# Transposed one-hots of the edge sweep: built in layer 0, kept in DRAM, and loaded again by layers 1 and 2

A Trainium2 kernel in raw Bass, reviewed for correctness before it was run.

## The reference

~~~python
import numpy as np
import jax
import jax.numpy as jnp
def _softmax(x, axis=-1):
    return jax.nn.softmax(x, axis=axis)
def _gelu(x):
    return jax.nn.gelu(x, approximate=True)
def _silu(x):
    return jax.nn.silu(x)
def _sigmoid(x):
    return jax.nn.sigmoid(x)
def _layernorm(x, axis=-1, eps=1e-05):
    m = jnp.mean(x, axis=axis, keepdims=True)
    v = jnp.var(x, axis=axis, keepdims=True)
    return (x - m) / jnp.sqrt(v + eps)
def _scatter_add(tgt, idx, src, axis=0):
    return tgt.at[idx].add(src)
def _segment_sum(src, seg, n):
    return jax.ops.segment_sum(src, seg, n)
kernel_name = 'mk_gnn_ffn_d1_gnn_r16_6a6ccc'
def setup_inputs(seed: int=0):
    np.random.seed(seed)
    _w = jnp.asarray
    def _rec_inputs():
        import jax
        import jax.numpy as jnp
        _gk = jax.random.key(seed)
        x = -0.000364 + 1 * jax.random.normal(jax.random.fold_in(_gk, 1), (3125, 768), jnp.float32)
        src = jax.random.randint(jax.random.fold_in(_gk, 2), (50000,), 0, 3125, jnp.int32)
        dst = jax.random.randint(jax.random.fold_in(_gk, 3), (50000,), 0, 3125, jnp.int32)
        _o = jnp.argsort(dst, stable=True)
        src = src[_o]
        dst = dst[_o]
        return (x, src, dst)
    x, src, dst = _rec_inputs()
    def _L0_gnn_setup():
        import jax, jax.numpy as jnp
        import numpy as np
        N_NODES = 1250
        N_EDGES = 6250
        D_IN = 768
        NEG_SLOPE = 0.2
        def _gat_layer(x, W, attn_l, attn_r, bias, src, dst, num_heads, head_dim, use_elu):
            N = x.shape[0]
            z = (x @ W).reshape(N, num_heads, head_dim)
            el = jnp.sum(z * attn_l, axis=-1)
            er = jnp.sum(z * attn_r, axis=-1)
            e = jax.nn.leaky_relu(el[src] + er[dst], NEG_SLOPE)
            m = jax.ops.segment_max(e, dst, num_segments=N)
            ex = jnp.exp(e - m[dst])
            denom = jax.ops.segment_sum(ex, dst, num_segments=N)
            alpha = ex / denom[dst]
            msg = alpha[:, :, None] * z[src]
            out = jax.ops.segment_sum(msg, dst, num_segments=N)
            out = out + z
            out = out + bias.reshape(1, num_heads, head_dim)
            if use_elu:
                out = jax.nn.elu(out)
            return out.reshape(N, num_heads * head_dim)
        key = jax.random.key(seed)
        ks = jax.random.split(key, 16)
        node_features = jax.random.normal(ks[0], (N_NODES, D_IN), dtype=jnp.float32)
        src = jax.random.randint(ks[1], (N_EDGES,), 0, N_NODES)
        dst = jax.random.randint(ks[2], (N_EDGES,), 0, N_NODES)
        s = 1.0 / np.sqrt(D_IN)
        inp = {'node_features': node_features, 'src': src, 'dst': dst}
        heads = [(12, 64), (12, 64), (1, 768)]
        for i, (H, D) in enumerate(heads):
            inp[f'W{i}'] = jax.random.normal(ks[3 + 4 * i], (D_IN, H * D), dtype=jnp.float32) * s
            inp[f'al{i}'] = jax.random.normal(ks[4 + 4 * i], (H, D), dtype=jnp.float32) * s
            inp[f'ar{i}'] = jax.random.normal(ks[5 + 4 * i], (H, D), dtype=jnp.float32) * s
            inp[f'b{i}'] = jnp.zeros((H * D,), dtype=jnp.float32)
        return inp
    _L0_gnn_all = _L0_gnn_setup()
    _L0_gnn_in = {k: v for k, v in _L0_gnn_all.items() if k in ('W0', 'al0', 'ar0', 'b0', 'W1', 'al1', 'ar1', 'b1', 'W2', 'al2', 'ar2', 'b2')}
    del _L0_gnn_all
    def _L0_ffn_setup():
        import jax, jax.numpy as jnp
        import numpy as np
        B, S, H, F, E, TOP_K = (4, 128, 768, 192, 8, 2)
        key = jax.random.key(seed)
        ks = jax.random.split(key, 6)
        x = jax.random.normal(ks[0], (B, S, H), dtype=jnp.float32)
        Wr = jax.random.normal(ks[1], (E, H), dtype=jnp.float32) * 0.02
        Wi = jax.random.normal(ks[2], (E, F, H), dtype=jnp.float32) * 0.02
        bi = jnp.zeros((E, F), dtype=jnp.float32)
        Wo = jax.random.normal(ks[3], (E, H, F), dtype=jnp.float32) * 0.02
        bo = jnp.zeros((E, H), dtype=jnp.float32)
        return {'x': x, 'Wr': Wr, 'Wi': Wi, 'bi': bi, 'Wo': Wo, 'bo': bo}
    _L0_ffn_all = _L0_ffn_setup()
    _L0_ffn_in = {k: v for k, v in _L0_ffn_all.items() if k in ('Wr', 'Wi', 'bi', 'Wo', 'bo')}
    del _L0_ffn_all
    return {'x': x, 'src': src, 'dst': dst, 'L0_gnn_W0': _L0_gnn_in['W0'], 'L0_gnn_al0': _L0_gnn_in['al0'], 'L0_gnn_ar0': _L0_gnn_in['ar0'], 'L0_gnn_b0': _L0_gnn_in['b0'], 'L0_gnn_W1': _L0_gnn_in['W1'], 'L0_gnn_al1': _L0_gnn_in['al1'], 'L0_gnn_ar1': _L0_gnn_in['ar1'], 'L0_gnn_b1': _L0_gnn_in['b1'], 'L0_gnn_W2': _L0_gnn_in['W2'], 'L0_gnn_al2': _L0_gnn_in['al2'], 'L0_gnn_ar2': _L0_gnn_in['ar2'], 'L0_gnn_b2': _L0_gnn_in['b2'], 'L0_ffn_Wr': _L0_ffn_in['Wr'], 'L0_ffn_Wi': _L0_ffn_in['Wi'], 'L0_ffn_bi': _L0_ffn_in['bi'], 'L0_ffn_Wo': _L0_ffn_in['Wo'], 'L0_ffn_bo': _L0_ffn_in['bo']}
def reference(x, src, dst, L0_gnn_W0, L0_gnn_al0, L0_gnn_ar0, L0_gnn_b0, L0_gnn_W1, L0_gnn_al1, L0_gnn_ar1, L0_gnn_b1, L0_gnn_W2, L0_gnn_al2, L0_gnn_ar2, L0_gnn_b2, L0_ffn_Wr, L0_ffn_Wi, L0_ffn_bi, L0_ffn_Wo, L0_ffn_bo):
    import jax
    import jax.numpy as jnp
    def _L0_gnn_ref(node_features, W0, al0, ar0, b0, W1, al1, ar1, b1, W2, al2, ar2, b2, src, dst):
        import jax, jax.numpy as jnp
        import numpy as np
        N_NODES = 1250
        N_EDGES = 6250
        D_IN = 768
        NEG_SLOPE = 0.2
        def _gat_layer(x, W, attn_l, attn_r, bias, src, dst, num_heads, head_dim, use_elu):
            N = x.shape[0]
            z = (x @ W).reshape(N, num_heads, head_dim)
            el = jnp.sum(z * attn_l, axis=-1)
            er = jnp.sum(z * attn_r, axis=-1)
            e = jax.nn.leaky_relu(el[src] + er[dst], NEG_SLOPE)
            m = jax.ops.segment_max(e, dst, num_segments=N)
            ex = jnp.exp(e - m[dst])
            denom = jax.ops.segment_sum(ex, dst, num_segments=N)
            alpha = ex / denom[dst]
            msg = alpha[:, :, None] * z[src]
            out = jax.ops.segment_sum(msg, dst, num_segments=N)
            out = out + z
            out = out + bias.reshape(1, num_heads, head_dim)
            if use_elu:
                out = jax.nn.elu(out)
            return out.reshape(N, num_heads * head_dim)
        x = _gat_layer(node_features, W0, al0, ar0, b0, src, dst, 12, 64, True)
        x = _gat_layer(x, W1, al1, ar1, b1, src, dst, 12, 64, True)
        x = _gat_layer(x, W2, al2, ar2, b2, src, dst, 1, 768, False)
        return x
    def _L0_ffn_ref(x, Wr, Wi, bi, Wo, bo):
        import jax, jax.numpy as jnp
        import numpy as np
        B, S, H, F, E, TOP_K = (4, 128, 768, 192, 8, 2)
        xf = x.reshape(-1, x.shape[-1])
        router_logits = jnp.einsum('th,eh->te', xf, Wr)
        topk_vals, topk_idx = jax.lax.top_k(router_logits, TOP_K)
        routing_weights = jax.nn.softmax(topk_vals, axis=-1)
        h = jnp.einsum('th,efh->etf', xf, Wi) + bi[:, None, :]
        h = jax.nn.gelu(h, approximate=False)
        expert_out = jnp.einsum('etf,ehf->eth', h, Wo) + bo[:, None, :]
        expert_out = jnp.transpose(expert_out, (1, 0, 2))
        gathered = jnp.take_along_axis(expert_out, topk_idx[:, :, None], axis=1)
        out = jnp.einsum('tk,tkh->th', routing_weights, gathered)
        return out.reshape(x.shape)
    x = x + _L0_gnn_ref(_layernorm(x, axis=-1), L0_gnn_W0, L0_gnn_al0, L0_gnn_ar0, L0_gnn_b0, L0_gnn_W1, L0_gnn_al1, L0_gnn_ar1, L0_gnn_b1, L0_gnn_W2, L0_gnn_al2, L0_gnn_ar2, L0_gnn_b2, src, dst)
    x = x + _L0_ffn_ref(_layernorm(x, axis=-1)[None], L0_ffn_Wr, L0_ffn_Wi, L0_ffn_bi, L0_ffn_Wo, L0_ffn_bo)[0]
    return x
_drawn_inputs = setup_inputs
def setup_inputs(seed=0):
    import zlib
    import numpy as np
    out = dict(_drawn_inputs(seed))
    spreads = {'L0_gnn_b0': (0.0, 0.1),
     'L0_gnn_b1': (0.0, 0.1),
     'L0_gnn_b2': (0.0, 0.1),
     'L0_ffn_bi': (0.0, 0.8),
     'L0_ffn_bo': (0.0, 0.1)}
    factors = {'L0_gnn_ar0': 5.005, 'L0_gnn_ar1': 6.214}
    for name, (base, spread) in spreads.items():
        noise = np.random.default_rng([zlib.crc32(name.encode()), seed]).standard_normal(out[name].shape)
        drawn = base * np.exp(spread * noise) if base else spread * noise
        out[name] = jnp.asarray(drawn.astype(out[name].dtype))
    for name, factor in factors.items():
        out[name] = (out[name] * factor).astype(out[name].dtype)
    return out
~~~

## The kernel before

This version passed the check below.

Parts that the change does not touch are left out, as marked.

~~~python
from contextlib import ExitStack
import concourse.bass as bass
from concourse import mybir
F32 = mybir.dt.float32
F32R = mybir.dt.float32r
BF16 = mybir.dt.bfloat16
I32 = mybir.dt.int32
U32 = mybir.dt.uint32
U8 = mybir.dt.uint8
ALU = mybir.AluOpType
ACT = mybir.ActivationFunctionType
AX_X = mybir.AxisListType.X
P = 128
N, D = 3125, 768
NE = 50000
NB = -(-N // P)
NPAD = NB * P
LAST = N - (NB - 1) * P
KC = D // P
ET = -(-NE // P)
HEADS = (12, 12, 1)
HMAX = max(HEADS)
G = 5
NBUF = 4
IN_ARENA = 3
ER_LEAD = 3
LOW = 256
U = G * NBUF
VISITS = ET + NB - 1
V = -(-VISITS // G) * G
NG = V // G
NI = -(-NG // NBUF)
LAST_GROUPS = NG - (NI - 1) * NBUF
ROW = D + HMAX
PITCH = -(-(D + 2 * HMAX) // 64) * 64
SLOT = D + 2 * HMAX
HALF = D // 2
SPLIT = ((2, 7, 10, 12, 17), (2, 7, 10, 12, 17), (1, 4, 7, 11, 14, 17))
RING = 6
EX, FF = 8, 192
F = EX * FF
FH = FF // 2
TOP = 2
LN_IN, LN_ADD, LN_OUT = 5, 5, 3
HELD = 12
NS = (TOP * N + EX * (P - 1)) // P
AHEAD_X = 4
EARLY = 16
K_ORDER = (1, 2, 3, 4, 5, 0)
NO_NODE = -1.0
SLOPE = 0.2
EPS = 1e-5
# ... lines 53 to 68 left out
class Block:
    def __init__(self, c, i=None):
        self.q = c % 2
        self.n = c if i is None else i * 2 + c
        self.turn = c // 2 if i is None else i + c // 2
        self.reuse = i is not None or c >= 2
        self.rows = LAST if i is None and c == NB - 1 else P
        self.fixed = i is None
    def row0(self):
        return self.n * P
def gnn_ffn(nc, x, edges, gnn, ffn, out):
    with ExitStack() as ctx:
        def sb(name, shape, dt=F32):
            return ctx.enter_context(nc.sbuf_tensor(name, shape, dt))
        def sem(name):
            return ctx.enter_context(nc.semaphore(name))
        table = [nc.dram_tensor(f"table{l}", (NPAD, PITCH), F32, kind="Internal").ap()
                 for l, h in enumerate(HEADS)]
        normed = nc.dram_tensor("normed", (NPAD, D), F32, kind="Internal").ap()
        local = nc.dram_tensor("local", (V, P), U8, kind="Internal").ap()
        mixed = [nc.dram_tensor(f"mixed{l}", (NPAD, D), F32, kind="Internal").ap() for l in range(3)]
        PS = ctx.enter_context(nc.psum_tensor("PS", [P, 8, 512], F32))
        with nc.sbuf_tensor("arena_h", [P, 2 * IN_ARENA * G * SLOT], BF16) as arena_h:
            pass
        arena = sb("arena", [P, IN_ARENA * G * SLOT])
        with nc.sbuf_tensor("W_rest_r", [P, 3, KC, D + 2 * HMAX], F32R) as W_rest_r:
            pass
        W = sb("W", [P, 3, KC, D + 2 * HMAX])
        with nc.sbuf_tensor("parts", [P, RING, 2, ROW], F32R) as parts:
            with nc.sbuf_tensor("S_weighted", [P, NBUF, G, P], F32) as S_weighted:
                pass
        with nc.sbuf_tensor("iota_i", [P, V], I32) as iota_i:
            pass
        with nc.sbuf_tensor("xT_rest", [P, 2, D], F32R) as xT_rest:
            with nc.sbuf_tensor("local_rows", [P, 4 * P], BF16) as local_rows:
                below = EX * 2 * 2 * HALF - KC * (D + 2 * HMAX) - 2 * D - 2 * P
                with nc.sbuf_tensor("below_W", [P, below], F32) as below_W:
                    with nc.sbuf_tensor("W_lead", [P, KC, D + 2 * HMAX], F32R) as W_lead:
# ... lines 107 to 112 left out
        W_REST = 3 * KC * (D + 2 * HMAX) - KC * F
# ... lines 114 to 131 left out
        b_k = sb("b_k", [1, V + 1], I32)
        b_g = sb("b_g", [1, NG, 4], U8)
        b_of = sb("b_of", [1, NG + ER_LEAD, 8], I32)
        ends = sb("ends", [1, NB], I32)
        turns = sb("turns", [1, NS], U8)
# ... lines 137 to 141 left out
        with nc.sbuf_tensor("place_first", [P, TOP, EARLY, P], BF16) as place_first:
            pass
        S = sb("S", [P, NBUF, G, P], F32R)
        with nc.sbuf_tensor("local_b", [P, NBUF, G * P], U8) as local_b:
            with nc.sbuf_tensor("ST_b", [P, NBUF, G * P], BF16) as ST_b:
                pass
        ST = sb("ST", [P, NBUF, G, P])
        with nc.sbuf_tensor("place_last", [P, TOP, NB - EARLY, P], BF16) as place_last:
# ... lines 150 to 171 left out
        s_last_bias = sem("s_last_bias"); s_bias_added = sem("s_bias_added")
        s_lgT = sem("s_lgT"); s_lgT_rows = sem("s_lgT_rows")
        s_filled = sem("s_filled")
        s_late_places = sem("s_late_places")
        s_base = sem("s_base"); s_x_kept = [sem("s_x_kept0"), sem("s_x_kept1")]
        s_in = [sem("s_in0"), sem("s_in1")]
        s_in_used = sem("s_in_used"); s_stat = sem("s_stat"); s_std = sem("s_std")
        s_rows = sem("s_rows"); s_xTp = sem("s_xTp"); s_xT = sem("s_xT"); s_zp = sem("s_zp"); s_zr = sem("s_zr")
        s_tab = sem("s_tab"); s_stored = [sem("s_stored0"), sem("s_stored1")]
        s_W_lead = sem("s_W_lead"); s_W_rest = sem("s_W_rest"); s_xT_rest = sem("s_xT_rest")
        s_gmT = sem("s_gmT"); s_diag = sem("s_diag"); s_gmB = sem("s_gmB"); s_erm = sem("s_erm")
        s_leading = sem("s_leading"); s_rest = sem("s_rest"); s_ones = sem("s_ones")
        s_tick = sem("s_tick")
        s_z = [sem(f"s_z{j}") for j in range(U)]
        s_dl = sem("s_dl"); s_local = sem("s_local"); s_lb = [sem(f"s_lb{j}") for j in range(NBUF // 2)]
        s_S = sem("s_S"); s_apart = sem("s_apart"); s_ST = sem("s_ST"); s_er = sem("s_er"); s_pre = sem("s_pre")
        s_exp = sem("s_exp"); s_msg = sem("s_msg"); s_agg = sem("s_agg"); s_acc_free = sem("s_acc_free")
        s_sums = sem("s_sums"); s_sums_st = sem("s_sums_st")
        s_router = sem("s_router"); s_summed = sem("s_summed"); s_turnable = sem("s_turnable")
        s_ln_in = [sem(f"s_ln_in{j}") for j in range(LN_IN)]; s_bound = sem("s_bound")
        s_lg = sem("s_lg"); s_kept = [sem(f"s_kept{j}") for j in range(LN_OUT)]
        s_kept_x2 = [sem(f"s_kept_x2{j}") for j in range(LN_IN)]
        s_d = sem("s_d"); s_e = sem("s_e"); s_pairs = sem("s_pairs"); s_ranks = sem("s_ranks")
        s_onehots = sem("s_onehots"); s_slotted = sem("s_slotted"); s_numbered = sem("s_numbered"); s_tokens_p = sem("s_tokens_p"); s_routed = sem("s_routed")
        s_xg = [sem(f"s_xg{n}") for n in range(AHEAD_X)]; s_xgTp = sem("s_xgTp"); s_xgT = sem("s_xgT")
        s_up = sem("s_up"); s_gelu = sem("s_gelu"); s_hTp = sem("s_hTp"); s_hT = sem("s_hT"); s_down = sem("s_down")
        s_bi = sem("s_bi"); s_biased = sem("s_biased")
        s_y = sem("s_y"); s_added = [sem("s_added0"), sem("s_added1")]
        s_spare = sem("s_spare"); s_gated = sem("s_gated"); s_gates_p = sem("s_gates_p"); s_gates = sem("s_gates")
        s_dve = sem("s_dve"); s_acts = sem("s_acts"); s_pool = sem("s_pool"); s_den = sem("s_den"); s_tick_act = sem("s_tick_act"); s_tick_dve = sem("s_tick_dve")
        flat_PS = PS[:, :, :].rearrange("p b n -> p (b n)")
        AHEAD = U
        def sweep_nodes(eng, stages, chain=None, per=0, count=NB, rolled=True, start=0):
            def steps(i, ts):
                for t in ts:
                    for stage, lead in stages:
                        if i is not None or 0 <= t + lead < count:
                            stage(Block(t + lead, i))
            if not rolled:
                steps(None, range(-max(lead for _, lead in stages), count - min(lead for _, lead in stages)))
                return
            steps(None, range(start - max(lead for _, lead in stages), 2))
            trips = (count - 4) // 2
            with eng.Fori(1, 1 + trips) as i:
# ... lines 216 to 218 left out
            if chain:
                chain.leave(trips)
            steps(None, range(2 + 2 * trips, count - min(lead for _, lead in stages)))
        def free_again(eng, b, sem, l):
            if b.reuse:
# ... lines 224 to 232 left out
        def sum_width(l):
            return D + max(HEADS[l], 2)
        def table_width(l):
            return D + (2 * HEADS[l] if HEADS[l] > 1 else 1)
# ... lines 237 to 257 left out
        def split_before(l):
            left_out = [sum(at >= LAST_GROUPS * G for at in x) for x in SPLIT[:l]]
            return NI * sum(len(x) for x in SPLIT[:l]) - sum(left_out)
        def uses(jj):
            return NI if jj < LAST_GROUPS else NI - 1
        def prep(at, n):
# ... lines 264 to 349 left out
        def _(sp):
            sp.wait_ge(s_const, 3)
            whole = NE // P
            for c in range(4):
                n = min(P, whole - c * P)
                sp.dma_start(tile_ends()[0:n, 2 * c:2 * c + 2], edges[c * P:c * P + n, 2 * P - 2:2 * P]).then_inc(s_dst, 16)
            for l, h in enumerate(HEADS):
                used = D + (2 * h if h > 1 else h)
                sp.dma_start(table[l][0:N, used:PITCH], x[:, used - D:PITCH - D]).then_inc(s_filled, 16)
                sp.dma_start(table[l][N:NPAD, used:PITCH], x[0:NPAD - N, used - D:PITCH - D]).then_inc(s_filled, 16)
            def load(l):
                def begin(b):
# ... lines 362 to 373 left out
            for l in range(3):
# ... lines 375 to 377 left out
                    for b in range(2):
                        load(l)(Block(b))
                    sp.wait_ge(s_sums_st, 16 * NB * l + 16)
                sweep_nodes(sp, [(load(l), 0)] + ([(copy_x, 0)] if l == 0 else []), start=2 if l else 0)
                if l < 2:
                    sp.wait_ge(s_rows, NB * (l + 1))
                    sp.dma_start(bias[:, :], gnn[l]["b"].partition_broadcast(P)).then_inc(s_bias, 16)
                if l == 0:
                    sp.wait_ge(s_dl, 4)
                    for c in range(4):
                        n = min(P, V - c * P)
                        sp.dma_start(local[c * P:c * P + n, :], local_codes[0:n, c * P:(c + 1) * P]).then_inc(s_local, 16)
                    sp.dma_start(out[N:NPAD + 2 * P, :], x[0:NPAD + 2 * P - N, :]).then_inc(s_spare, 16)
                    sp.dma_start(last_bias[:, :], gnn[2]["b"].partition_broadcast(P)).then_inc(s_last_bias, 16)
                    sp.wait_ge(s_local, 16 * 4)
                for g in range(0, NG, 2):
                    groups = min(2, NG - g)
                    used = NG * l + max(0, g + groups - NBUF)
                    if used:
                        sp.wait_ge(s_ST, used)
                    jj = g % NBUF
                    sp.dma_start(local_b[:, jj:jj + groups, :].rearrange("p g e -> p (g e)"),
                                 local[g * G:(g + groups) * G, :].rearrange("g e -> (g e)").partition_broadcast(P)
                                 ).then_inc(s_lb[jj // 2], 16)
            for q in range(2):
                sp.wait_ge(s_x_kept[q], 16 * (NB // 2 + 1 - q))
            def load_sums(b):
                sp.wait_ge(s_sums_st, 16 * (NB * 2 + b + 2))
                if b >= LN_IN:
                    sp.wait_ge(*ln_stored(s_kept_x2, b - LN_IN, LN_IN))
                    sp.wait_ge(s_turnable, b - LN_IN + 1)
                sp.dma_start(ln_sum(b), mixed[2][b * P:(b + 1) * P, :]).then_inc(s_ln_in[b % LN_IN], 16)
            def load_kept(b):
                if b >= LN_ADD:
                    sp.wait_ge(s_summed, b - LN_ADD + 1)
                sp.dma_start(ln_kept(b), out[b * P:(b + 1) * P, :]).then_inc(s_ln_in[b % LN_IN], 16)
            early = 2
            sp.wait_ge(s_agg, V * 3 + AHEAD - 2 * G)
            for b in range(early):
                load_sums(b)
# ... lines 418 to 435 left out
        def _(pool):
# ... lines 437 to 457 left out
            for c in range(4):
                n = min(P, V - c * P)
                nc.gpsimd.indirect_dma_start(ek[0:n, c * 2 * P:(c + 1) * 2 * P], None, edges[:, :],
                                             bass.IndirectOffsetOnAxis(tki[0:n, c:c + 1], 0)).then_inc(s_rows_k, 16)
# ... lines 462 to 531 left out
        def _(act):
# ... lines 533 to 590 left out
            def edge_sweep(l):
                H = HEADS[l]
                def leading(g, i, jj):
                    for j in range(G):
# ... lines 595 to 601 left out
                        else:
                            act.wait_ge(s_exp, g + (NG * l + 1))
                        act.wait_ge(s_agg, U * i + (V * l + at + 1))
                        if H > 1:
# ... lines 606 to 638 left out
                def weights(g, jj):
                    act.wait_ge(s_pre, g + (NG * l + 1))
                    if H > 1:
                        nc.scalar.activation(weights_of(l, jj), wt[:, jj, :, 0:H], ACT.Exp)
                    nc.scalar.activation(edge_heads(l, jj), wt[:, jj, :, 0:H], ACT.Exp).then_inc(s_exp, 1)
                def one_hots(g, jj):
                    act.wait_ge(s_agg, G * g + (V * l + AHEAD - (NBUF - 1) * G))
                    if l or not isinstance(g, int) or g:
                        act.wait_ge(s_S, g + NG * l)
                    for j in range(G):
                        o = nc.scalar.activation(apart[:, j, :], iota_row[:, :], ACT.Abs, scale=-1.0,
                                                 bias=dst_k[:, bass.ds(g * G + j, 1)])
                    o.then_inc(s_apart, 1)
                    act.wait_ge(s_apart, g + (NG * sum(h > 1 for h in HEADS[:l]) + 1))
                    nc.scalar.activation(S[:, jj, :, :], apart[:, :, :], ACT.Relu, scale=-1.0,
                                         bias=ones[:, 0:1]).then_inc(s_S, 1)
# ... lines 655 to 732 left out
        def _(pe):
# ... lines 734 to 743 left out
            for c in range(4):
                n = min(P, V - c * P)
                last = nc.tensor.matmul(PS[0:n, 1, c:c + 1], entered()[:, c * P:c * P + n], ones[0:NB - 1, 0:1],
                                        start=True, stop=True)
            last.then_inc(s_tk, 1)
            pe.wait_ge(s_rows_f, 1)
            for j in range(2):
                for c in range(4):
                    n = min(P, V - c * P)
                    last = nc.tensor.transpose(PS[:, 2 + j, c * P:c * P + n],
                                               rows_f()[0:n, (2 * c + j) * P:(2 * c + j + 1) * P], ident[0:n, 0:n])
            last.then_inc(s_turned, 1)
            def turn_rows(l, banks):
                def turn(b):
                    pe.wait_ge(s_rows, b.n + (NB * l + 1))
                    free_again(pe, b, s_xT_rest, l)
                    if l and b.fixed and b.n < 2:
                        pe.wait_ge(s_acc_free, NB * l + 1 + b.n)
                    for k in range(KC):
# ... lines 763 to 766 left out
            def node_sweep(l):
                def product(b, ks):
                    for k in ks:
                        if b.fixed and b.n == 0 and k == K_ORDER[-1]:
                            pe.wait_ge(s_W_rest, KC * (l + 1))
                        rows = [x[:, k * P:(k + 1) * P] for x in (xT_lead(b.q), xT_rest[:, b.q, :])]
                        W_parts = W_lead[:, k, 0:z_width(l)], W_low(l, k)
                        for x_part, W_part in ((0, 0), (0, 1), (1, 0)):
                            start, stop = k == K_ORDER[0] and x_part == W_part, k == K_ORDER[-1] and x_part == 1
                            nc.tensor.matmul(PS[:, 4 + 2 * b.q, :], rows[x_part], W_parts[W_part][:, 0:512],
                                             start=start, stop=stop)
# ... lines 778 to 790 left out
                H = HEADS[l]
                pe.wait_ge(s_zr, NB * (l + 1))
                pe.wait_ge(s_tab, NB * (l + 1))
                nc.tensor.transpose(PS[0:H, 7, 0:P], gm[:, 0:H], ident[:, :]).then_inc(s_gmT, 1)
                pe.wait_ge(s_diag, l + 1)
                nc.tensor.matmul(PS[:, 7, P:P + H], ones[0:H, :], gmb[0:H, 0, 0:H], start=True, stop=True).then_inc(s_gmB, 1)
            def edge_sweep(l):
                H = HEADS[l]
                for bank in range(4):
                    nc.tensor.matmul(PS[:, bank, :], zeros_h[:, 0:P], zeros_h[:, :], start=True, stop=True)
                def blocks_of(g):
                    return nc.values_load_multi_w_load_instructions(
                        b_of[0:1, bass.ds(g, 1), 0:G].rearrange("o i j -> o (i j)"), engines=[mybir.EngineType.PE],
                        min_val=0, max_val=NB - 1,
                        skip_runtime_bounds_check_because="b(k) is a sum of NB - 1 comparisons")[1]
                def er_of_edges(g, jj, j, b):
                    if j == 0:
                        pe.wait_ge(s_ST, g + (NG * l + 1))
                    for part in range(3):
                        o = nc.tensor.matmul(er_of(l, jj)[:, j, :], ST_b[:, jj, j * P:(j + 1) * P],
                                             erp[:, bass.ds(b * (6 * H) + part * 2 * H, 2 * H)],
                                             start=(part == 0), stop=(part == 2))
                    if j == G - 1:
                        o.then_inc(s_er, 1)
                def add_up(g, i, jj, j, b):
                    at = jj * G + j
                    odd = (b + l) % 2
                    flat = PS[:, :, :].rearrange("p b n -> p (b n)")
                    if at in SPLIT[l]:
                        n = SPLIT[l].index(at)
                        pe.wait_ge(s_rest, len(SPLIT[l]) * i + (n + 1 + split_before(l)))
                        onehot = S[:, jj, j, :]
                        rows = [parts[:, n, part, :] for part in range(2)]
# ... lines 824 to 827 left out
                    pe.wait_ge(s_acc_free, (b & (LOW - 1)) + (NB * l + 1))
                    if H > 1 and j == 0:
                        pe.wait_ge(s_S, g + (NG * l + 1))
                    for c, n in ((0, HALF), (1, sum_width(l) - HALF)):
                        for row in rows:
                            o = nc.tensor.matmul(flat[:, bass.ds(odd * 1024 + 512 * c, n)], onehot,
                                                 row[:, c * HALF:c * HALF + n], start=False, stop=True, skip_group_check=True)
                    o.then_inc(s_agg, 1)
                def body(i, last):
                    groups = LAST_GROUPS if last else NBUF
                    for jj in range(groups):
                        g = NBUF * i + jj
                        ahead = not last or jj + ER_LEAD < groups
                        now = blocks_of(g)
                        for j in range(G):
                            add_up(g, i, jj, j, now[j])
                            if j == 0 and ahead:
                                later = blocks_of(g + ER_LEAD)
                            if j in (1, 3) and ahead:
                                for n in ((0, 1), (2, 3, 4))[j // 2]:
                                    er_of_edges(g + ER_LEAD, (jj + ER_LEAD) % NBUF, n, later[n])
                pe.wait_ge(s_erm, l + 1)
                for g in range(ER_LEAD):
                    now = blocks_of(g)
                    for j in range(G):
                        er_of_edges(g, g, j, now[j])
                with pe.Fori(0, NI - 1) as i:
                    body(i, False)
                body(NI - 1, True)
            for l in range(3):
                node_sweep(l)
                edge_sweep(l)
            def turn(b):
                pe.wait_ge(s_turnable, b + 1)
                if b >= 2:
                    pe.wait_ge(s_xT, NB * 3 + b - 1)
                for k in range(KC):
                    o = nc.tensor.transpose(ln_banks(b)[:, k * P:(k + 1) * P], ln_out(b)[:, k * P:(k + 1) * P],
                                            ident[:, :])
                o.then_inc(s_xTp, 1)
            def logits(b):
# ... lines 869 to 896 left out
            for j in range(TOP):
                pe.wait_ge(s_onehots, j + 1)
                pe.wait_ge(s_numbered, j + 1)
                for b in range(NB):
                    if b == EARLY:
                        pe.wait_ge(s_late_places, j + 1)
                    o = nc.tensor.matmul(PS[:, 6, 0:2 * NS], at_place(j, b), numbers()[:, :, j, b, :],
                                         start=(j == 0 and b == 0), stop=(j == TOP - 1 and b == NB - 1))
            o.then_inc(s_tokens_p, 1)
            def gates_of(j):
                pe.wait_ge(s_gated, j + 1)
                for b in range(NB):
                    o = nc.tensor.matmul(PS[:, 7, 0:3 * NS], at_place(j, b), at_gate()[:, :, j, b, :],
                                         start=(j == 0 and b == 0), stop=(j == TOP - 1 and b == NB - 1))
                if j == TOP - 1:
                    o.then_inc(s_gates_p, 1)
# ... lines 913 to 916 left out
            def turn_tokens(b):
                pe.wait_ge(s_xg[b.n % AHEAD_X], 16 * (b.n // AHEAD_X) + 16)
                if b.reuse or b.n:
                    pe.wait_ge(s_xgT, b.n)
                for k in range(KC):
# ... lines 922 to 939 left out
            def down(b):
                e = experts[1] if b.q == 0 else experts[2] if b.fixed and b.n == NS - 1 else experts[0]
                pe.wait_ge(s_hT, b.n + 1)
                pe.wait_ge(s_y, 3 if b.fixed and b.n == 1 else b.n + 1)
                flat = WoT[:, :, :, :, :].rearrange("p e c j d -> p (e c j d)")
                for c in range(2):
# ... lines 946 to 965 left out
        def _(dve):
# ... lines 967 to 969 left out
            def augment(l, k, j):
                H = HEADS[l]
# ... lines 972 to 1007 left out
            link(nc.vector.tensor_tensor(tile[0:tail, 3:4], visit[0:tail, 3:4], PS[0:tail, 1, 3:4], ALU.subtract))
            nc.vector.tensor_scalar(gate[:, 0:3].bitcast(U32), tile[:, 0:3], float(ET - 1), None, ALU.min).then_inc(s_tki, 1)
            nc.vector.tensor_scalar(gate[0:tail, 3:4].bitcast(U32), tile[0:tail, 3:4], float(ET - 1), None, ALU.min).then_inc(s_tki, 1)
            link(nc.vector.tensor_scalar(base[:, 0:3], PS[:, 1, 0:3], float(P), None, ALU.mult))
            link(nc.vector.scalar_tensor_tensor(out=base[0:tail, 3:4], in0=PS[0:tail, 1, 3:4], scalar=float(P), in1=late,
# ... lines 1013 to 1031 left out
            for c in range(4):
# ... lines 1033 to 1035 left out
                nc.vector.tensor_scalar(local_codes[0:n, c * P:(c + 1) * P], local_rows[0:n, c * P:(c + 1) * P], 1.0, P + 1.0,
                                        ALU.add, ALU.min).then_inc(s_dl, 1)
            link(nc.vector.tensor_scalar(own_code[:, :], own[:, :], 1.0, None, ALU.add))
            def tables():
# ... lines 1040 to 1057 left out
            def in_ready(b, l):
                per = (1, 2, 2)[l]
                uses = NB // 2 + 1 - b.q
                dve.wait_ge(s_in[b.q], 16 * per * b.turn + 16 * (per + uses * sum((1, 2, 2)[:l])))
            def moments(b, rows):
                st = stats[:, b.q, :]
# ... lines 1064 to 1079 left out
            def divided(b, u, l):
                H = HEADS[l]
# ... lines 1082 to 1089 left out
            def node_sweep(l):
                H = HEADS[l]
                def begin(b):
# ... lines 1093 to 1095 left out
                    else:
# ... lines 1097 to 1099 left out
                        link(nc.vector.tensor_tensor(u, u, bias[:, :], ALU.add))
                        nc.vector.tensor_scalar(m, u, 0.0, None, ALU.min).then_inc(s_stat, 1)
                def finish(b):
                    free_again(dve, b, s_xTp, l)
                    if l == 0:
                        normalise(b, in0(b.q), 0)
                    else:
                        u, m = in0(b.q), in1(b.q)
                        dve.wait_ge(s_std, b.n + (NB * l + 1))
                        link(nc.vector.scalar_tensor_tensor(out=xr(b.q), in0=u, scalar=0.0, in1=m,
                                                            op0=ALU.max, op1=ALU.add))
                    dve.sem_inc(s_rows, 1)
                    dve.sem_inc(s_in_used, 1)
                def end(b):
                    dve.wait_ge(s_zr, b.n + (NB * l + 1))
                    el, er = zr(b.q, D + H)[:, D:D + H], zr(b.q, D + 2 * H)[:, D + H:D + 2 * H]
                    nc.vector.tensor_copy(ert_flat(l)[:, bass.ds(b.n * H, H)], er)
                    link(nc.vector.tensor_tensor(gm[0:b.rows, 0:H], gm[0:b.rows, 0:H], el[0:b.rows], ALU.max))
                    if H > 1:
                        link(nc.vector.tensor_scalar(er, el, SLOPE, None, ALU.mult))
# ... lines 1120 to 1148 left out
                dve.wait_ge(s_gmT, l + 1)
                link(nc.vector.tensor_reduce(gmb[0:H, 1, 0:1], PS[0:H, 7, 0:P], AX_X, ALU.max))
                nc.vector.tensor_scalar(gmb[0:H, 0, 0:H], ident[0:H, 0:H], gmb[0:H, 1, 0:1], None,
                                        ALU.mult).then_inc(s_diag, 1)
# ... lines 1153 to 1157 left out
                if H > 1:
                    link(nc.vector.tensor_reduce(shift[:, :], PS[:, 7, P:P + H], AX_X, ALU.max))
                    link(nc.vector.tensor_scalar(shift[:, :], shift[:, :], 0.0, None, ALU.max))
                    link(nc.vector.tensor_tensor(first, ert3, highest, ALU.add))
                    link(nc.vector.scalar_tensor_tensor(out=first, in0=first, scalar=SLOPE, in1=first, op0=ALU.mult, op1=ALU.max))
                    link(nc.vector.tensor_scalar(first, first, -1.0, shift[:, 0:1], ALU.mult, ALU.add))
                    link(nc.vector.scalar_tensor_tensor(out=second, in0=ert3, scalar=SLOPE, in1=first, op0=ALU.mult, op1=ALU.add))
                    link(nc.vector.tensor_tensor(first, ert3, first, ALU.add))
                else:
                    link(nc.vector.tensor_copy(first, ert3))
                    link(nc.vector.tensor_tensor(ert3, ert3, highest, ALU.add))
                    link(nc.vector.scalar_tensor_tensor(out=second, in0=ert3, scalar=SLOPE, in1=ert3, op0=ALU.mult, op1=ALU.max))
                part = [erp[:, 0:NB * 6 * H].rearrange("p (b j h) -> p b j h", b=NB, j=3)[:, :, j, :] for j in range(3)]
                link(nc.vector.tensor_copy(part[0], e3))
                link(nc.vector.tensor_tensor(e3, e3, part[0], ALU.subtract))
                link(nc.vector.tensor_copy(part[1], e3))
                nc.vector.tensor_tensor(part[2], e3, part[1], ALU.subtract).then_inc(s_erm, 1)
            def edge_sweep(l):
                H = HEADS[l]
                def turned(g, i, jj):
                    dve.wait_ge(s_lb[jj // 2], 16 * i + 16 * (uses(jj - jj % 2) * l + 1))
                    nc.vector.tensor_scalar(ST_b[:, jj, :], local_b[:, jj, :], own_code[:, 0:1], None,
                                            ALU.is_equal).then_inc(s_ST, 1)
                def exponents(g, i, jj):
                    er = er_of(l, jj)
                    t, u = wt[:, jj, :, 0:H], wu[:, :, 0:H]
                    def logits():
                        dve.wait_ge(s_er, g + (NG * l + 1))
                        for j in range(jj * G, (jj + 1) * G):
                            dve.wait_ge(s_z[j], 16 * i + 16 * (uses(jj) * l + 1))
                        dc.mark(nc.vector.tensor_tensor(u, edge_heads(l, jj), er[:, :, 0:H], ALU.add))
                    def leaky():
                        dc.follow()
                        dc.mark(nc.vector.scalar_tensor_tensor(out=u, in0=u, scalar=SLOPE, in1=u, op0=ALU.mult, op1=ALU.max))
                    def less_bound():
                        dc.follow()
                        dc.mark(nc.vector.tensor_tensor(u, u, er[:, :, H:2 * H], ALU.subtract))
                    def limit():
                        dc.follow()
                        nc.vector.tensor_scalar(t, u, 0.0, None, ALU.min).then_inc(s_pre, 1)
                    def both_logits():
                        dve.wait_ge(s_er, g + (NG * l + 1))
                        for j in range(jj * G, (jj + 1) * G):
                            dve.wait_ge(s_z[j], 16 * i + 16 * (uses(jj) * l + 1))
                        dc.mark(nc.vector.scalar_tensor_tensor(out=wu[:, :, 0:2 * H], in0=edge_heads(l, jj, 2), scalar=shift[:, 0:1],
                                                               in1=er, op0=ALU.subtract, op1=ALU.add))
                    def higher():
                        dc.follow()
                        nc.vector.tensor_tensor(t, u, wu[:, :, H:2 * H], ALU.max).then_inc(s_pre, 1)
                    if H > 1:
                        return both_logits, higher
# ... lines 1209 to 1223 left out
                def rest(g, i, jj, j):
                    at = jj * G + j
                    n = SPLIT[l].index(at)
                    row = edge_row(l, at)
                    dve.wait_ge(s_leading, len(SPLIT[l]) * i + (n + 1 + split_before(l)))
                    high, low = (parts[:, n, part, :] for part in range(2))
                    if H > 1:
                        nc.vector.tensor_tensor(low[:, 0:D + H], row[:, 0:D + H], f32(high[:, 0:D + H]), ALU.subtract).then_inc(s_rest, 1)
                    else:
                        weight = row[:, D:D + 1]
                        nc.vector.tensor_tensor(low[:, D:D + 2], weight.broadcast_to([P, 2]), f32(high[:, D:D + 2]), ALU.subtract)
                        nc.vector.scalar_tensor_tensor(out=low[:, 0:D], in0=row[:, 0:D], scalar=weight,
                                                       in1=f32(high[:, 0:D]), op0=ALU.mult, op1=ALU.subtract).then_inc(s_rest, 1)
                def weigh(g, i, jj, steps, turn_next):
                    dve.wait_ge(s_exp, g + (NG * l + 1))
                    if H == 1:
                        dve.wait_ge(s_agg, G * g + (V * l + G))
                    for j in range(G):
                        message(g, i, jj, j)
                        if H > 1 and j >= 2 and jj * G + j - 2 in SPLIT[l]:
                            rest(g, i, jj, j - 2)
                        if j == 1 and turn_next:
                            turned(g + NBUF, i + 1, jj)
                        if steps and 1 <= j <= min(3, len(steps)):
                            steps[j - 1]()
                        if j == 3 and steps and H == 1:
                            steps[3]()
                def body(i, left=NG):
                    for jj in range(min(NBUF, left)):
                        g = NBUF * i + jj
                        more = jj + 1 < left
                        steps = exponents(g + 1, i + (jj + 1) // NBUF, (jj + 1) % NBUF) if more else None
                        weigh(g, i, jj, steps, left > NBUF + jj)
                if H == 1:
                    for jj in range(NBUF):
                        o = nc.vector.tensor_copy(columns(jj), iota_row[:, :])
                    dc.link(o)
                for jj in range(NBUF - 1):
                    turned(jj, 0, jj)
                turned(NBUF - 1, 0, NBUF - 1)
                if H > 1:
                    rest_of_W(l + 1, K_ORDER[:-1], 0)
                if H == 1:
                    for q in range(2):
                        dve.wait_ge(s_stored[q], 16 * (NB // 2 + 1 - q) * (l + 1))
                    for jj in range(2):
                        o = nc.vector.memset(group_rows(l, jj)[:, :, D + 1:D + 2], 1.0)
                    dc.link(o)
                for step in exponents(0, 0, 0):
                    step()
                if H == 1:
                    for q in range(2):
                        dve.wait_ge(s_x_kept[q], 16 * (NB // 2 + 1 - q))
                    for jj in range(2, NBUF):
                        o = nc.vector.memset(group_rows(l, jj)[:, :, D + 1:D + 2], 1.0)
# ... lines 1279 to 1326 left out
            def choose(b0, b1, choices):
# ... lines 1328 to 1339 left out
                for j in choices:
                    link(reduce(v[j], scores, AX_X, ALU.max))
                    link(tt(t, scores, over_experts(v[j]), ALU.is_equal))
                    link(tt(t, t, ranked, ALU.mult))
                    link(reduce(best, t, AX_X, ALU.max))
                    link(tt(one[:, j], ranked, over_experts(best), ALU.is_equal))
                    if j == 0:
                        link(nc.vector.scalar_tensor_tensor(out=of_blocks(routing("lg")), in0=one[:, 0], scalar=-3.0e38, in1=scores,
                                                            op0=ALU.mult, op1=ALU.add))
                        scores = of_blocks(routing("lg"))
                if 1 not in choices:
                    return
                if b1 == NB:
# ... lines 1353 to 1444 left out
            link(tt(number, number, PS[:, 6, NS:2 * NS], ALU.add))
            ts(token_of[:, :], number, -1.0, 0.0, ALU.add, ALU.max).then_inc(s_routed, 1)
            ended = routing("ended")[0:1, :].rearrange("o (s e) -> o s e", e=EX)
            link(tt(ended, iota_row[0:1, 0:NS].unsqueeze(2).broadcast_to([1, NS, EX]),
# ... lines 1449 to 1512 left out
_INS = ["x", "edges"] + [f"L0_gnn_{n}{i}" for i in range(3) for n in ("W", "al", "ar", "b")] + [
    f"L0_ffn_{n}" for n in ("Wr", "Wi", "bi", "Wo", "bo")]
def kernel(**inputs):
# ... lines 1516 to 1535 left out
    for name in _INS:
        a = laid_out(name)
        arrays[f"in_{name}"] = a
        args[name] = nc.dram_tensor(f"in_{name}", a.shape, mybir.dt.from_np(a.dtype), kind="ExternalInput").ap()
    out = nc.dram_tensor("out_0", (NPAD + 2 * P, D), F32, kind="ExternalOutput").ap()
# ... lines 1541 to 1546 left out
~~~

## The change

The transposed one-hot matrices `ST_b` depend only on the edge list, so all three layers use the same ones. Layer 0 still builds them on the Vector engine from the broadcast codes in `local_b`, and the SP queue now also stores each pair of groups to the new DRAM tensor `turned_kept`. Layers 1 and 2 load the pairs straight into `ST_b`, so the Vector engine drops 83 compares per layer. The tensor engine then waits on the load semaphore `s_lb` instead of `s_ST`, and SP paces its loads by `s_er`.

~~~diff
--- before.py
+++ after.py
@@ -85,8 +85,9 @@
         table = [nc.dram_tensor(f"table{l}", (NPAD, PITCH), F32, kind="Internal").ap()
                  for l, h in enumerate(HEADS)]
         normed = nc.dram_tensor("normed", (NPAD, D), F32, kind="Internal").ap()
         local = nc.dram_tensor("local", (V, P), U8, kind="Internal").ap()
+        turned_kept = nc.dram_tensor("turned_kept", (P, NG, G * P), BF16, kind="Internal").ap()
         mixed = [nc.dram_tensor(f"mixed{l}", (NPAD, D), F32, kind="Internal").ap() for l in range(3)]
         PS = ctx.enter_context(nc.psum_tensor("PS", [P, 8, 512], F32))
         with nc.sbuf_tensor("arena_h", [P, 2 * IN_ARENA * G * SLOT], BF16) as arena_h:
             pass
@@ -183,8 +184,9 @@
         s_leading = sem("s_leading"); s_rest = sem("s_rest"); s_ones = sem("s_ones")
         s_tick = sem("s_tick")
         s_z = [sem(f"s_z{j}") for j in range(U)]
         s_dl = sem("s_dl"); s_local = sem("s_local"); s_lb = [sem(f"s_lb{j}") for j in range(NBUF // 2)]
+        s_kept_ST = [sem(f"s_kept_ST{j}") for j in range(NBUF // 2)]
         s_S = sem("s_S"); s_apart = sem("s_apart"); s_ST = sem("s_ST"); s_er = sem("s_er"); s_pre = sem("s_pre")
         s_exp = sem("s_exp"); s_msg = sem("s_msg"); s_agg = sem("s_agg"); s_acc_free = sem("s_acc_free")
         s_sums = sem("s_sums"); s_sums_st = sem("s_sums_st")
         s_router = sem("s_router"); s_summed = sem("s_summed"); s_turnable = sem("s_turnable")
@@ -389,17 +391,33 @@
                         sp.dma_start(local[c * P:c * P + n, :], local_codes[0:n, c * P:(c + 1) * P]).then_inc(s_local, 16)
                     sp.dma_start(out[N:NPAD + 2 * P, :], x[0:NPAD + 2 * P - N, :]).then_inc(s_spare, 16)
                     sp.dma_start(last_bias[:, :], gnn[2]["b"].partition_broadcast(P)).then_inc(s_last_bias, 16)
                     sp.wait_ge(s_local, 16 * 4)
+                def keep_turned(g):
+                    groups, jj = min(2, NG - g), g % NBUF
+                    sp.wait_ge(s_ST, g + groups)
+                    sp.dma_start(turned_kept[:, g:g + groups, :], ST_b[:, jj:jj + groups, :]).then_inc(s_kept_ST[jj // 2], 16)
+                if l == 1:
+                    for j in range(NBUF // 2):
+                        sp.wait_ge(s_kept_ST[j], 16 * len(range(2 * j, NG, NBUF)))
                 for g in range(0, NG, 2):
                     groups = min(2, NG - g)
-                    used = NG * l + max(0, g + groups - NBUF)
+                    used = max(0, g + groups - NBUF)
+                    jj = g % NBUF
+                    if l:
+                        sp.wait_ge(s_er, NG * l + used)
+                        sp.dma_start(ST_b[:, jj:jj + groups, :], turned_kept[:, g:g + groups, :]).then_inc(s_lb[jj // 2], 16)
+                        continue
                     if used:
                         sp.wait_ge(s_ST, used)
-                    jj = g % NBUF
                     sp.dma_start(local_b[:, jj:jj + groups, :].rearrange("p g e -> p (g e)"),
                                  local[g * G:(g + groups) * G, :].rearrange("g e -> (g e)").partition_broadcast(P)
                                  ).then_inc(s_lb[jj // 2], 16)
+                    if g >= NBUF:
+                        keep_turned(g - NBUF)
+                if l == 0:
+                    for g in range((NG - 1) // 2 * 2 - NBUF + 2, NG, 2):
+                        keep_turned(g)
             for q in range(2):
                 sp.wait_ge(s_x_kept[q], 16 * (NB // 2 + 1 - q))
             def load_sums(b):
                 sp.wait_ge(s_sums_st, 16 * (NB * 2 + b + 2))
@@ -802,11 +820,13 @@
                     return nc.values_load_multi_w_load_instructions(
                         b_of[0:1, bass.ds(g, 1), 0:G].rearrange("o i j -> o (i j)"), engines=[mybir.EngineType.PE],
                         min_val=0, max_val=NB - 1,
                         skip_runtime_bounds_check_because="b(k) is a sum of NB - 1 comparisons")[1]
-                def er_of_edges(g, jj, j, b):
-                    if j == 0:
-                        pe.wait_ge(s_ST, g + (NG * l + 1))
+                def er_of_edges(lap, g, jj, j, b):
+                    if j == 0 and l == 0:
+                        pe.wait_ge(s_ST, g + 1)
+                    if j == 0 and l:
+                        pe.wait_ge(s_lb[jj // 2], 16 * lap + 16 * (uses(jj - jj % 2) * l + 1))
                     for part in range(3):
                         o = nc.tensor.matmul(er_of(l, jj)[:, j, :], ST_b[:, jj, j * P:(j + 1) * P],
                                              erp[:, bass.ds(b * (6 * H) + part * 2 * H, 2 * H)],
                                              start=(part == 0), stop=(part == 2))
@@ -844,14 +864,14 @@
                             if j == 0 and ahead:
                                 later = blocks_of(g + ER_LEAD)
                             if j in (1, 3) and ahead:
                                 for n in ((0, 1), (2, 3, 4))[j // 2]:
-                                    er_of_edges(g + ER_LEAD, (jj + ER_LEAD) % NBUF, n, later[n])
+                                    er_of_edges(i + (jj + ER_LEAD) // NBUF, g + ER_LEAD, (jj + ER_LEAD) % NBUF, n, later[n])
                 pe.wait_ge(s_erm, l + 1)
                 for g in range(ER_LEAD):
                     now = blocks_of(g)
                     for j in range(G):
-                        er_of_edges(g, g, j, now[j])
+                        er_of_edges(0, g, g, j, now[j])
                 with pe.Fori(0, NI - 1) as i:
                     body(i, False)
                 body(NI - 1, True)
             for l in range(3):
@@ -1174,9 +1194,11 @@
                 nc.vector.tensor_tensor(part[2], e3, part[1], ALU.subtract).then_inc(s_erm, 1)
             def edge_sweep(l):
                 H = HEADS[l]
                 def turned(g, i, jj):
-                    dve.wait_ge(s_lb[jj // 2], 16 * i + 16 * (uses(jj - jj % 2) * l + 1))
+                    dve.wait_ge(s_lb[jj // 2], 16 * i + 16)
+                    if not isinstance(i, int) or i:
+                        dve.wait_ge(s_kept_ST[jj // 2], 16 * i)
                     nc.vector.tensor_scalar(ST_b[:, jj, :], local_b[:, jj, :], own_code[:, 0:1], None,
                                             ALU.is_equal).then_inc(s_ST, 1)
                 def exponents(g, i, jj):
                     er = er_of(l, jj)
@@ -1241,9 +1263,9 @@
                     for j in range(G):
                         message(g, i, jj, j)
                         if H > 1 and j >= 2 and jj * G + j - 2 in SPLIT[l]:
                             rest(g, i, jj, j - 2)
-                        if j == 1 and turn_next:
+                        if j == 1 and turn_next and l == 0:
                             turned(g + NBUF, i + 1, jj)
                         if steps and 1 <= j <= min(3, len(steps)):
                             steps[j - 1]()
                         if j == 3 and steps and H == 1:
@@ -1257,11 +1279,10 @@
                 if H == 1:
                     for jj in range(NBUF):
                         o = nc.vector.tensor_copy(columns(jj), iota_row[:, :])
                     dc.link(o)
-                for jj in range(NBUF - 1):
+                for jj in range(NBUF if l == 0 else 0):
                     turned(jj, 0, jj)
-                turned(NBUF - 1, 0, NBUF - 1)
                 if H > 1:
                     rest_of_W(l + 1, K_ORDER[:-1], 0)
                 if H == 1:
                     for q in range(2):
~~~

## The check

The check is the build for the chip, then a run in the instruction-level simulator with its race detector on. The run must end, and the outputs must be finite and agree with the reference within bounds. The ways it can end:

A. it passes
B. a data race: two accesses to the same memory (SBUF, PSUM or DRAM) that nothing orders, a PSUM bank conflict among them
C. a semaphore race: a wait that different increments can meet, or an increment or clear that is not ordered with a wait and can change what the wait sees
D. deadlock or hang: instructions wait on each other for ever, whether the build finds the cycle, the simulator stops, or the run times out
E. NaN or inf turns up in an output or on the way
F. wrong values: finite, but they differ from the reference by more than the check allows
G. a read of memory that was never written or still holds another tile's data, or an access out of bounds
H. the build refuses the kernel: no space, an operand or instruction that the hardware rules do not allow, or a check of the builder such as low-precision accumulation
I. the chip stops the program with an error

## The review, before the run

Sizes used: NB = 25, V = 415, NG = 83, NBUF = 4, NI = 21, LAST_GROUPS = 3.

**Stores in layer 0: safe.**
- The loop keeps g = 0..78. The tail `range((NG - 1) // 2 * 2 - NBUF + 2, NG, 2)` adds 80 and 82. That is 21 stores per semaphore, matching `16 * len(range(2 * j, NG, NBUF))` = 336.
- Each store waits `s_ST >= g + groups`.
- A rewrite of the slot waits `s_kept_ST >= 16 * i`, which is exactly the previous lap's store. The next store on that semaphore needs a later `s_ST`, so no two are in flight together.
- No cycle: `turned(4)` needs load 4 and store 0, and both need only `s_ST >= 2`.

**DRAM read after write: safe.** SP waits for both full counts before its first layer 1 load. All 83 groups are written, and shapes and dtype match.

**Loads in layers 1 and 2: safe.**
- `s_lb` gains 21 DMAs per semaphore per layer, since `uses(0)` = `uses(2)` = 21. Layer 1's first wait is 352, its 22nd DMA.
- `lap = i + (jj + ER_LEAD) // NBUF` gives 20 for groups 80 to 82.
- Load g waits for `NG * l + g - 2`, so groups g-4 and g-3 have been read. For g = 82 it waits for 79, which covers group 78.
- The prologue needs only loads 0 and 2, whose `used` is 0. Group 4 needs er of groups 0 and 1. No deadlock.

**Leftover `s_ST` users:** every visible wait is now confined to layer 0. An omitted one expecting `NG * 3` would hang.

**`ST` aliases:** loads may now land during the node sweep's tail, whereas the Vector engine used to write `ST_b` after it. An omitted scratch view inside `ST` would race; none is visible.

**What `s_ST` also ordered.** Before, the tensor engine's write of `er_of(l, jj)` waited for `turned`, and so for earlier Vector work. That edge is gone in layers 1 and 2.

In steady state another edge replaces it. er of g+3 reuses the slot of g-1 and is issued after `add_up(g, ..., 0)`. That call must wait for group g's message or `s_rest`. Those follow `s_exp`, and so the Vector reads of er for g-1.

The start of layer 2 has no such replacement. The Vector engine increments `s_erm` at the end of `node_sweep`. Only then, with H == 1, does it run `nc.vector.tensor_copy(columns(jj), iota_row[:, :])` for four slots, followed by `dc.link(o)`. Formerly `turned(0..3)` came after that link, so `s_ST` told the tensor engine that the copies were complete.

Now `range(NBUF if l == 0 else 0)` is empty. The tensor engine passes `pe.wait_ge(s_erm, l + 1)`, which precedes the copies. It then passes `s_lb`, which depends only on SP and on layer 1's `s_er`. Nothing orders er of groups 0, 1 and 2 against the copies.

This matters if `columns(jj)` is in PSUM. Its definition is omitted, but `iota_row` already sits in SBUF, so four more SBUF copies would serve no purpose. One copy per slot makes sense if each lies in its slot's er bank. Accumulators fill banks 0 to 3, leaving 4 to 7 for four er slots.

The Vector copies into banks 4, 5 and 6 are then unordered with the matmul writes there. Disjoint columns do not help: the Trainium skill's PSUM page says two engines on one bank and quadrant at once collide whatever the address. Layer 1 makes no such copies. Group 3 in layer 2 is safe behind group 0's first message.

The fix is for the tensor engine to wait in layer 2 on a semaphore raised after the copies, or to make the copies before `s_erm`.

**Numerics:** 0 and 1 in bf16 survive the round trip exactly.

**Least trusted place:** the first three er groups of layer 2 against the `columns` copies. The main doubts are the omitted definition and whether the detector flags a pair that may miss each other in time.

A 0.29, B 0.59, C 0.02, D 0.04, E 0.01, F 0.02, G 0.01, H 0.01, I 0.01

Forecast: B.

## The result

The version failed with a data race.

~~~text
PsumBankConflict: PSUM bank conflict (core 0): PE WRITE(PS) and the earlier DVE WRITE(PS) both use PSUM bank 4, partitions 0-31, and nothing orders them: the earlier instruction is DVE instruction #2282 and engine PE is only synchronized with DVE instructions through #2281. Two engines may not access one 2048-byte PSUM bank within the same 32-partition quadrant at the same time, reads included and whether or not their bytes overlap (here partitions 0-127 on DVE and 0-127 on PE): the bank is one single-ported RAM per partition and the hardware does not arbitrate. On trn2 the NEFF runs to completion and NRT reports TRAINIUM_NC_ERROR_TYPE_PSUM_COLLISION (NRT_EXEC_COMPLETED_WITH_ERR, code 1004), a colliding read can return corrupted data and a colliding Activation or DVE write is mostly dropped; measured for every pairing of a PE write, an Activation read or write and a DVE read or write in one block, clean across quadrants and across banks. Order the two with a semaphore wait, or put them on different banks. (neuron-cc's scheduler fences such pairs, in a pass concourse does not run; Tile serializes the accesses to each PSUM bank.)
Prior Instruction I-25380 : DVE TensorCopy out=[dt.float32@PS_set+2176:[[4096, 128], [1, 128]]] in=[dt.float32@iota_row_set:[[128, 128], [1, 128]]] 
Current Instruction I-15742 :  PE Matmult out=[dt.float32@PS_set+2048:[[4096, 128], [1, 2]]] in=[dt.bfloat16@erp_set:R[PE_tmp_15740][[1800, 128], [1, 2]], dt.bfloat16@ST_b_set:[[2560, 128], [1, 128]]] start_tensor_calc=True stop_tensor_calc=False tile_size=(128, 128) tile_position=(0, 0) 
~~~

## The repair

A later version passed the same check. Against the failing version:

~~~diff
--- before.py
+++ after.py
@@ -180,18 +180,19 @@
         s_rows = sem("s_rows"); s_xTp = sem("s_xTp"); s_xT = sem("s_xT"); s_zp = sem("s_zp"); s_zr = sem("s_zr")
         s_tab = sem("s_tab"); s_stored = [sem("s_stored0"), sem("s_stored1")]
         s_W_lead = sem("s_W_lead"); s_W_rest = sem("s_W_rest"); s_xT_rest = sem("s_xT_rest")
         s_gmT = sem("s_gmT"); s_diag = sem("s_diag"); s_gmB = sem("s_gmB"); s_erm = sem("s_erm")
         s_leading = sem("s_leading"); s_rest = sem("s_rest"); s_ones = sem("s_ones")
         s_tick = sem("s_tick")
         s_z = [sem(f"s_z{j}") for j in range(U)]
         s_dl = sem("s_dl"); s_local = sem("s_local"); s_lb = [sem(f"s_lb{j}") for j in range(NBUF // 2)]
         s_kept_ST = [sem(f"s_kept_ST{j}") for j in range(NBUF // 2)]
+        s_columns = sem("s_columns")
         s_S = sem("s_S"); s_apart = sem("s_apart"); s_ST = sem("s_ST"); s_er = sem("s_er"); s_pre = sem("s_pre")
         s_exp = sem("s_exp"); s_msg = sem("s_msg"); s_agg = sem("s_agg"); s_acc_free = sem("s_acc_free")
         s_sums = sem("s_sums"); s_sums_st = sem("s_sums_st")
         s_router = sem("s_router"); s_summed = sem("s_summed"); s_turnable = sem("s_turnable")
         s_ln_in = [sem(f"s_ln_in{j}") for j in range(LN_IN)]; s_bound = sem("s_bound")
         s_lg = sem("s_lg"); s_kept = [sem(f"s_kept{j}") for j in range(LN_OUT)]
         s_kept_x2 = [sem(f"s_kept_x2{j}") for j in range(LN_IN)]
         s_d = sem("s_d"); s_e = sem("s_e"); s_pairs = sem("s_pairs"); s_ranks = sem("s_ranks")
         s_onehots = sem("s_onehots"); s_slotted = sem("s_slotted"); s_numbered = sem("s_numbered"); s_tokens_p = sem("s_tokens_p"); s_routed = sem("s_routed")
@@ -861,18 +862,20 @@
                         now = blocks_of(g)
                         for j in range(G):
                             add_up(g, i, jj, j, now[j])
                             if j == 0 and ahead:
                                 later = blocks_of(g + ER_LEAD)
                             if j in (1, 3) and ahead:
                                 for n in ((0, 1), (2, 3, 4))[j // 2]:
                                     er_of_edges(i + (jj + ER_LEAD) // NBUF, g + ER_LEAD, (jj + ER_LEAD) % NBUF, n, later[n])
                 pe.wait_ge(s_erm, l + 1)
+                if H == 1:
+                    pe.wait_ge(s_columns, 1)
                 for g in range(ER_LEAD):
                     now = blocks_of(g)
                     for j in range(G):
                         er_of_edges(0, g, g, j, now[j])
                 with pe.Fori(0, NI - 1) as i:
                     body(i, False)
                 body(NI - 1, True)
             for l in range(3):
                 node_sweep(l)
@@ -1274,18 +1277,19 @@
                     for jj in range(min(NBUF, left)):
                         g = NBUF * i + jj
                         more = jj + 1 < left
                         steps = exponents(g + 1, i + (jj + 1) // NBUF, (jj + 1) % NBUF) if more else None
                         weigh(g, i, jj, steps, left > NBUF + jj)
                 if H == 1:
                     for jj in range(NBUF):
                         o = nc.vector.tensor_copy(columns(jj), iota_row[:, :])
                     dc.link(o)
+                    dve.sem_inc(s_columns)
                 for jj in range(NBUF if l == 0 else 0):
                     turned(jj, 0, jj)
                 if H > 1:
                     rest_of_W(l + 1, K_ORDER[:-1], 0)
                 if H == 1:
                     for q in range(2):
                         dve.wait_ge(s_stored[q], 16 * (NB // 2 + 1 - q) * (l + 1))
                     for jj in range(2):
                         o = nc.vector.memset(group_rows(l, jj)[:, :, D + 1:D + 2], 1.0)
~~~

## Which parts matter

Each of these was run through the same check:

- only the part of the repair at lines 189 to 189 (from `s_S = sem("s_S"); s_apart = sem("s_apart"); s_ST = sem("s_ST"); s_er =`) of the failing version: failed with a data race, as before
- the repair without its part at lines 870 to 870 (from `for g in range(ER_LEAD):`) of the failing version: failed with a data race, as before
- the repair without its part at lines 1283 to 1283 (from `for jj in range(NBUF if l == 0 else 0):`) of the failing version: deadlocked ("DeadlockException: Deadlock detected! / simulate(): machine quiescent with 6 timeline(s) still parked — deadlock: /   core 0 I-15730: parked on SemWait { wait: SyncWait { sync_type: semaphore, id: 177, ant_name: Some("s_columns"), wait_mode: sem_ge_imm, wait_value: Some(1), wait_reg: None }, receive_overhead_ns: 12 }")

## Why

**The two instructions.** The earlier access is a DVE `TensorCopy` from `iota_row_set` to `PS_set+2176`, 128 columns wide. It is one of the copies `nc.vector.tensor_copy(columns(jj), iota_row[:, :])` that the Vector engine makes when H == 1. The later access is a PE `Matmult` to `PS_set+2048`, two columns wide, with `ST_b_set` at offset 0 and `start_tensor_calc=True`.

A width of `2 * H` = 2 means H = 1, so this is layer 2. Offset 0 of `ST_b` means `jj` = 0 and `j` = 0, and the start flag means `part` = 0. In code order the first such matmul is the one for group 0 in the loop before the `Fori`.

**The bank.** A bank is 512 fp32 columns, so 2048 / 512 = 4. The matmul writes columns 0 to 1 of bank 4 and the copy writes columns 128 to 255 of it. The bytes do not overlap, but bank and quadrant do, and that is what the message reports.

**The lost order.** In the passing version the Vector engine ran the four copies, then `dc.link(o)`, then `turned` for four groups. Each `turned` raised `s_ST`. In layer 2 the tensor engine waited for `s_ST` >= 166 + 1 before group 0, and so also waited for the copies.

The change makes that loop `for jj in range(NBUF if l == 0 else 0):`, which is empty in layer 2. Two waits of `edge_sweep` remain before the first er matmul there.
- `pe.wait_ge(s_erm, l + 1)` is met by the last Vector instruction of `node_sweep`, which precedes the copies.
- The `s_lb` wait is met by SP's load of groups 0 and 1 in layer 2. That load waits for `s_er` of layer 1 and stands behind earlier SP work, and none of this follows the layer 2 copies.

The message agrees: PE is synchronized with DVE through #2281, and the copy is #2282. That #2281 is the instruction raising `s_erm` fits the code, but its listing is not shown.

**The repair.** `dve.sem_inc(s_columns)` stands after `dc.link(o)`. `pe.wait_ge(s_columns, 1)` stands between the `s_erm` wait and the first `er_of_edges`, for H == 1 only. Together they put all four copies before any er matmul of layer 2. This is a real order, and not merely a silenced check, provided `dc.link(o)` waits for the last copy to finish: the increment is a separate one, not attached to the copy. The body of `dc.link` is omitted, but the run with the race detector on found no race left. One count is enough, because only layer 2 has H == 1.

The runs of parts agree.
- The declaration of `s_columns` alone leaves the race.
- Without the tensor engine's wait, the race stays.
- Without the Vector engine's increment, the run deadlocks on `s_columns` >= 1.

In that last run the waiter is the tensor engine, just before the er matmuls of groups 0 to 2 in layer 2. The missing increment belongs in the Vector engine's `edge_sweep`, before `exponents(0, 0, 0)`. No engine holds it back, since it no longer exists. By the code the Vector engine then waits in `exponents` for an `s_er` that the tensor engine never reaches. Which timelines the other five are is not printed.

The DRAM tensor, the stores under `s_kept_ST`, SP's pacing by `s_er` and the `lap` arithmetic are unchanged in the passing version, so none of them needed mending.

**Not settled.** The bodies of `columns` and `dc.link` are omitted. Only bank 4 is reported. Whether the copies for slots 1 and 2 raced in the same way is likely from the code, but no message shows it. Moving the copies ahead of the instruction that raises `s_erm` may be another cure (not run), but `node_sweep` itself uses `PS[:, 7, P:P + H]` shortly before, so a copy into bank 7 would have to come after the last use of that.

## On a chip

Yes, it could do harm if the two writes overlap in time. The Trainium skill's PSUM page says the hardware does not arbitrate such a pair, that the run completes with a collision error (status 1004), and that a colliding Vector write is mostly dropped, which here would damage the `columns` data. Both instructions become free to go around the same event, `s_erm`, but no run on a chip is shown.

## The review in hindsight

The forecast was right, and for the right cause. The deciding step was to ask what `s_ST` had ordered beyond `ST_b` itself. The review found that "`s_ST` told the tensor engine that the copies were complete", that the loop range is now empty in layer 2, and that `s_erm` is raised before the copies.

The placement of `columns(jj)` in PSUM was inferred from there being one copy per slot of data already in SBUF. The message confirms it at bank 4, columns 128 to 255. The point that disjoint columns do not help also held: the matmul wrote columns 0 to 1.

The proposed fix, a semaphore raised after the copies and waited for in layer 2, is the repair that passed. One doubt was unneeded: the review wondered whether a pair that "may miss each other in time" would be flagged. The message rests on nothing ordering the two, not on a measured overlap.

## What to carry to other kernels

When a change removes a producer or moves a consumer to another semaphore, list everything that stood before the old increment on the producing engine, not only the data it was named for. Here `s_ST` also carried the order of the four `columns` copies made just before it, at least one of them into PSUM, and the new waits carried none of it. For PSUM compare banks and quadrants, since two engines may not access the same bank in the same quadrant at the same time, even on disjoint columns. A restored order needs both halves: without the wait the race stayed, and without the increment the run deadlocked.
